# A change to a kernel

A Trainium2 kernel in Tile for eight cores. Each change is traced through the code before it is run; then its result is given, and at the end why.

## The inputs

From the reference program:

~~~python
kernel_name = 'mk_flamingo_gated_d1_seqx_r4_f5d297'
~~~

The reference program's inputs, by name, type and shape, before any split over the cores:

~~~text
x: bfloat16 [4, 512, 512]
ctx_512: bfloat16 [4, 512, 128]
g_xattn: bfloat16 [1]
g_ffn: bfloat16 [1]
L0_xattn_W: bfloat16 [1, 256]
L0_xattn_b: bfloat16 [1]
L0_ffn_w1: bfloat16 [1408, 512]
L0_ffn_w2: bfloat16 [1408, 512]
L0_ffn_w3: bfloat16 [512, 1408]
~~~

## The kernel

This version passes the check below.

~~~python
from concourse import bass, mybir
from concourse.replica_groups import get_cc_xor_peer_info
ACT = mybir.ActivationFunctionType
OP = mybir.AluOpType
AX = mybir.AxisListType
BF = mybir.dt.bfloat16
F32 = mybir.dt.float32
F16 = mybir.dt.float16
I16 = mybir.dt.int16
P = 128
D = 512
H = 1408
NJ = 11
NW = 1408 * 512
MAGIC = 1536.0
def input_shard_spec():
    return {
        "x": (("core_a", "core_b"), "hbm", None),
        "ctx_512": (("core_a", "core_b"), None, None),
        "L0_ffn_w1": (("core_a", "core_b", "hbm"), None),
        "L0_ffn_w2": (("core_a", "core_b", "hbm"), None),
        "L0_ffn_w3": (("core_a", "core_b", "hbm"), None),
    }
def kernel(tc, ins, outs):
    nc = tc.nc
    V, S, G, T, SP = nc.vector, nc.scalar, nc.gpsimd, nc.tensor, nc.sync
    out = outs[0]
    out_rows = out.rearrange("b s d -> (b s) d")
    groups = [list(range(8))]
    cgroups = [(0, 4), (4, 8), (8, 11)]
    from contextlib import ExitStack
    with ExitStack() as es:
        sb = es.enter_context(tc.sbuf_pool(name="sb", bufs=1))
        ps = es.enter_context(tc.psum_pool(name="ps", bufs=1))
        def st(shape, dt, name):
            return sb.tile(shape, dt, name=name)
        def dep(frm, to):
            tc.add_manual_dep(
                frm.ins, to.ins.name,
                mybir.DependencyInfo(mybir.DependencyClass.Sync, mybir.DependencyReason.DATA), reason="order",
            )
        xb = st([P, 2, D], BF, "xb")
        xv = ins["x"][0].rearrange("(t p) d -> p t d", p=P)
        ctxn = st([P, 4, P], BF, "ctxn")
        wn = [st([88, 2, D], BF, f"wn{i}") for i in range(2)]
        w3n = st([64, H], BF, "w3n")
        gsb = st([P, 3], BF, "gsb")
        wcol = st([P, 2], BF, "wcol")
        def bc1(nm):
            return ins[nm].rearrange("(a o) -> a o", a=1).partition_broadcast(P)
        for i in range(2):
            SP.dma_start(out=wn[i][:], in_=ins[f"L0_ffn_w{i + 1}"].rearrange("(a p) d -> p a d", p=88))
        SP.dma_start(out=w3n[:], in_=ins["L0_ffn_w3"][:, :])
        SP.dma_start(out=ctxn[:], in_=ins["ctx_512"][0].rearrange("(p q) c -> p q c", q=4))
        SP.dma_start(out=wcol[:], in_=ins["L0_xattn_W"][0].rearrange("(c p) -> p c", p=P))
        SP.dma_start(out=xb[:, 0, :], in_=xv[:, 0, :])
        SP.dma_start(out=xb[:, 1, :], in_=xv[:, 1, :])
        E_ = mybir.EngineType
        es.enter_context(tc.manual_schedule(engines={E_.PE, E_.DVE, E_.Activation, E_.Pool}))
        onesb = st([P, 512], BF, "onesb")
        V.memset(onesb[:], 1.0)
        idb = st([P, P], BF, "idb")
        G.affine_select(idb[:], onesb[:, 0:P], pattern=[[1, P]], compare_op=OP.is_equal, fill=0.0, base=0, channel_multiplier=-1)
        G.dma_start(out=gsb[:, 1:2], in_=bc1("g_xattn"))
        G.dma_start(out=gsb[:, 0:1], in_=bc1("L0_xattn_b"))
        G.dma_start(out=gsb[:, 2:3], in_=bc1("g_ffn"))
        warm = st([P, 2], F32, "warm")
        S.activation(warm[:, 0:1], onesb[:, 0:1], ACT.Silu)
        ones = st([P, P], F32, "ones")
        V.memset(ones[:], 1.0 / NW)
        nhalf = st([P, 1], F32, "nhalf")
        V.memset(nhalf[:], -0.5)
        nmag = st([P, 1], F32, "nmag")
        V.memset(nmag[:], -MAGIC)
        mag = st([P, 1], F32, "mag")
        V.memset(mag[:], MAGIC)
        idh = st([P, P], F16, "idh")
        wsum = st([P, 6], F32, "wsum")
        V.memset(wsum[:], 0.0)
        part = st([P, 6], F32, "part")
        sm = ps.tile([P, 512], F32, name="sm", tag="sm")
        def warmup(n):
            for i in range(n):
                T.matmul(sm[:, 64:512], onesb[:, 0:P], onesb[:, 0:448], start=True, stop=True)
        every = st([P, 8, 6], F32, "every")
        w1all = [st([P, 8, 4, n], BF, f"w1all{a}") for a, n in enumerate((64, 112))]
        w2all = [st([P, 8, 4, n], BF, f"w2all{a}") for a, n in enumerate((64, 112))]
        w3all = st([P, 8, NJ, 64], BF, "w3all")
        recv = [st([P, 7, n], BF, f"recv{i}") for i, n in enumerate((256, 256, 256, 256))]
        cc = es.enter_context(
            tc.collective(
                replica_groups=groups,
                shared_outs=[every[:], w1all[0][:], w1all[1][:], w2all[0][:], w2all[1][:], w3all[:]] + [r[:] for r in recv],
                sems=10,
            )
        )
        pidG = G.partition_id()
        hm = st([P, 2], F32, "hm")
        G.memset(hm[:], 0.0)
        G.memset(hm[:, bass.ds(pidG % 2, 1)], 1.0)
        c = st([P, 2, D], F32, "c")
        xq = st([P, 2, D], F16, "xq")
        xT = st([P, 2, 4, P], BF, "xT")
        stt = st([P, 2, 6], F32, "stt")
        sx = st([P, 2], F32, "sx")
        nmean = st([P, 1], F32, "nmean")
        mv = st([P, 2, 2], F32, "mv")
        rr = st([P, 2], F32, "rr")
        rr2_ = st([P, 2], F32, "rr2")
        xc = st([P, 2, D], F32, "xc")
        sc_ = st([P, 2, D], F32, "sc_")
        mx = st([P, 2], F32, "mx")
        isx = st([P, 2], F32, "isx")
        ss = st([P, 2], F32, "ss")
        nk = st([P, 2], F32, "nk")
        nm4 = st([P, 2], F32, "nm4")
        nmt = st([P, 2], F32, "nmt")
        junk = st([P, D], F32, "junk")
        s12 = st([P, 2, 2], F32, "s12")
        fl2 = st([P, 2], F32, "fl2")
        kk = st([P, 2], F32, "kk")
        wm = st([P, 3], F32, "wm")
        ws = st([P, 3], F32, "ws")
        tg = st([P, 2], F32, "tg")
        k3 = st([P, 1], F32, "k3")
        k4 = st([P, 1], F32, "k4")
        k3d = st([P, 1], F32, "k3d")
        th = st([P, 2, D], F32, "th")
        thm = st([P, 2], F32, "thm")
        c1k = st([P, 2, D], F32, "c1k")
        wq = [[st([P, 4, n], BF, f"wq{i}{a}") for a, n in enumerate((64, 112))] for i in range(2)]
        w3q = st([P, NJ * 64], BF, "w3q")
        wi = es.enter_context(tc.sbuf_pool(name="wi", bufs=4))
        def c1_(t):
            return slice(t, t + 1)
        def bn(t):
            V.bn_stats(stt[:, t, :], xb[:, t, :])
        def aggr(t):
            c1 = c1_(t)
            V.bn_aggr(mv[:, t, :], stt[:, t, :])
        def aggr2(t):
            c1 = c1_(t)
            if t == 0:
                V.tensor_scalar(rr[:, c1], mv[:, t, 1:2], 1e-5, None, op0=OP.add)
            else:
                G.tensor_scalar(rr[:, c1], sx[:, 1:2], 1.0 / D, 1e-5, op0=OP.mult, op1=OP.add)
            G.tensor_tensor(rr[:, c1], rr[:, c1], nhalf[:], op=OP.pow)
        def sum1():
            S.activation(junk[:], xb[:, 1, :], ACT.Copy, accum_out=sx[:, 0:1])
            G.tensor_scalar(nmean[:], sx[:, 0:1], -1.0 / D, 0.0, op0=OP.mult, op1=OP.add)
            G.tensor_scalar(mv[:, 1, 0:1], sx[:, 0:1], 1.0 / D, 0.0, op0=OP.mult, op1=OP.add)
        def sq1():
            S.activation(junk[:], xb[:, 1, :], ACT.Square, bias=nmean[:], accum_out=sx[:, 1:2])
        def rr2(t):
            c1 = c1_(t)
            (V, G)[t].tensor_scalar(rr2_[:, c1], rr[:, c1], k4[:], 1.0, op0=OP.mult, op1=OP.add)
        def nm4_(t):
            (V, G)[t].tensor_scalar(nm4[:, c1_(t)], mv[:, t, 0:1], k4[:], -1.0, op0=OP.mult, op1=OP.mult)
        def nmt_(t):
            (V, G)[t].tensor_scalar(nmt[:, c1_(t)], thm[:, c1_(t)], k3d[:], mv[:, t, 0:1], op0=OP.mult, op1=OP.subtract)
        def tanh(t):
            S.activation(th[:, t, :], psj[:], ACT.Tanh, bias=sib[:, t : t + 1], scale=0.5, accum_out=thm[:, t : t + 1])
        def shift(t):
            c1 = c1_(t)
            (V, G)[t].tensor_scalar(nk[:, c1], rr[:, c1], nm4[:, c1], nmt[:, c1], op0=OP.mult, op1=OP.add)
        def xcenter(t, a=0, b=D):
            S.activation(xc[:, t, a:b], xb[:, t, a:b], ACT.Identity, scale=rr2_[:, t : t + 1], bias=nk[:, t : t + 1])
        def cadd(t, a=0, b=D):
            V.scalar_tensor_tensor(c[:, t, a:b], th[:, t, a:b], k3[:], xc[:, t, a:b], op0=OP.mult, op1=OP.add)
        def csq(t):
            S.activation(junk[:], c[:, t, :], ACT.Square, accum_out=ss[:, c1_(t)])
        def cmax(t):
            V.tensor_reduce(mx[:, c1_(t)], c[:, t, :], axis=AX.X, op=OP.max, apply_absolute_value=True)
        def xinv(t):
            c1 = c1_(t)
            V.tensor_scalar(mx[:, c1], mx[:, c1], 3.1622777e-11, 1.0 / 127.0, op0=OP.max, op1=OP.mult)
        def xinv2(t):
            c1 = c1_(t)
            V.reciprocal(isx[:, c1], mx[:, c1])
        def xquant(t, a=0, b=D):
            V.tensor_scalar(xq[:, t, a:b], c[:, t, a:b], isx[:, c1_(t)], MAGIC, op0=OP.mult, op1=OP.add)
        def xtrans(t, k0=0, k1=4):
            tp = ps.tile([P, 1024], F16, name="b", tag="b", bufs=7)
            for k in range(k0, k1):
                T.transpose(tp[:, (k - k0) * P : (k - k0 + 1) * P], xq[:, t, k * P : (k + 1) * P], idh[:])
            return tp
        def xevac(t, tp, k0=0, k1=4, eng=V):
            dst = xT[:, t, k0:k1].rearrange("p k m -> p (k m)")
            if eng is S:
                S.activation(dst, tp[:, 0 : (k1 - k0) * P], ACT.Identity, bias=nmag[:])
                return
            V.tensor_scalar(dst, tp[:, 0 : (k1 - k0) * P], MAGIC, None, op0=OP.subtract)
        def xrms(t):
            c1 = c1_(t)
            V.tensor_scalar(ss[:, c1], ss[:, c1], (1.0 + 1e-6) / D, 1e-11, op0=OP.mult, op1=OP.add)
            G.tensor_tensor(ss[:, c1], ss[:, c1], nhalf[:], op=OP.pow)
        def xscales(t):
            c1 = c1_(t)
            V.tensor_scalar(s12[:, t, :], wm[:, 0:2], ss[:, c1], mx[:, c1], op0=OP.mult, op1=OP.mult)
        def xtail():
            for t in range(2):
                V.reciprocal(fl2[:, c1_(t)], s12[:, t, 1:2])
            for t in range(2):
                V.tensor_scalar(amx[:, t, 2:3], fl2[:, c1_(t)], 1e-8, None, op0=OP.mult)
            for t in range(2):
                V.tensor_scalar(kk[:, c1_(t)], nmt[:, c1_(t)], -1.0, k3[:], op0=OP.mult, op1=OP.add)
            for t in range(2):
                V.tensor_scalar(s22[:, c1_(t)], s12[:, t, 1:2], s12[:, t, 1:2], 1.0 / H, op0=OP.mult, op1=OP.mult)
            for t in range(2):
                V.tensor_scalar(ypre[:, c1_(t)], s12[:, t, 1:2], wm[:, 2:3], tg[:, 1:2], op0=OP.mult, op1=OP.mult)
            for t in range(2):
                G.tensor_scalar(c1k[:, t, :], c[:, t, :], kk[:, c1_(t)], 1.0, op0=OP.add, op1=OP.mult)
        gate = st([P, 2, H], F32, "gate")
        av = st([P, 2, H], F32, "av")
        amx = st([P, 2, 5], F32, "amx")
        asq = st([P, 2, 3], F32, "asq")
        junk2 = st([P, 512], F32, "junk2")
        pcs = [(0, 0, 8, 0, 64), (1, 0, 4, 64, 176), (1, 4, 8, 64, 176), (1, 4, 6, 64, 176), (1, 6, 8, 64, 176)]
        def uview(tile_, t, g):
            a, r0, r1, i0, i1 = pcs[g]
            return tile_[:, t, :].rearrange("p (r i) -> p r i", i=176)[:, r0:r1, i0:i1]
        def piece_mm(t, wall, g, mid=None):
            a, r0, r1, i0, i1 = pcs[g]
            n = (r1 - r0) * (i1 - i0)
            pu = ps.tile([P, 512], F32, name="b", tag="b", bufs=7)
            pv = pu[:, 0:n].rearrange("p (r i) -> p r i", r=r1 - r0)
            for k in range(4):
                if k == 3 and mid is not None:
                    mid()
                T.matmul(pv, xT[:, t, k, :], wall[a][:, r0:r1, k, :], start=(k == 0), stop=(k == 3))
            return pv
        def gmm(t, g):
            pv = piece_mm(t, w1all, g)
            S.activation(uview(gate, t, g), pv, ACT.Silu, scale=s12[:, t, 0:1])
        def umm(t, g, pv=None):
            pv = piece_mm(t, w2all, g) if pv is None else pv
            V.tensor_tensor(uview(av, t, g), pv, uview(gate, t, g), op=OP.mult)
        def umax(t, g):
            m = (0, 1, 3, 3, 4)[g]
            V.tensor_reduce(amx[:, t, m : m + 1], uview(av, t, g), axis=AX.XY, op=OP.max, apply_absolute_value=True)
        def usq(t, g):
            a, r0, r1, i0, i1 = pcs[g]
            jv = junk2[:, 0 : (r1 - r0) * (i1 - i0)].rearrange("p (r i) -> p r i", r=r1 - r0)
            S.activation(jv, uview(av, t, g), ACT.Square, accum_out=asq[:, t, g : g + 1])
        am = st([P, 2], F32, "am")
        ypre = st([P, 2], F32, "ypre")
        s3 = {}
        ia = st([P, 2], F32, "ia")
        sa = st([P, 2], F32, "sa")
        yy = st([P, 2], F32, "yy")
        aq = st([P, 2, H], F16, "aq")
        aT = st([P, 2, NJ, P], BF, "aT")
        ob = st([P, 2, D], BF, "ob")
        s22 = st([P, 2], F32, "s22")
        def mpre(t):
            V.tensor_reduce(am[:, c1_(t)], amx[:, t, 0 : 3 + t], axis=AX.X, op=OP.max)
        def mscale(t):
            c1 = c1_(t)
            V.tensor_scalar(am[:, c1], amx[:, t, 3 + t : 4 + t], am[:, c1], 1.0 / 127.0, op0=OP.max, op1=OP.mult)
            V.reciprocal(ia[:, c1], am[:, c1])
        def bquant(a, b, eng):
            mquant(1, (a, b), eng)
        def mquant(t, gi, eng):
            a, b = gi if isinstance(gi, tuple) else cgroups[gi]
            sl = slice(a * P, b * P)
            if eng is S:
                S.activation(aq[:, t, sl], av[:, t, sl], ACT.Identity, scale=ia[:, c1_(t)], bias=mag[:])
            else:
                eng.tensor_scalar(aq[:, t, sl], av[:, t, sl], ia[:, c1_(t)], MAGIC, op0=OP.mult, op1=OP.add)
        def mtr(t, gi):
            a, b = cgroups[gi]
            tp = ps.tile([P, 1024], F16, name="b", tag="b", bufs=7)
            for j in range(a, b):
                T.transpose(tp[:, (j - a) * P : (j - a + 1) * P], aq[:, t, j * P : (j + 1) * P], idh[:])
            return tp
        def mevac(t, gi, tp, eng):
            a, b = cgroups[gi]
            n = (b - a) * P
            dst = aT[:, t, a:b].rearrange("p j m -> p (j m)")
            if eng is V:
                V.tensor_scalar(dst, tp[:, 0:n], MAGIC, None, op0=OP.subtract)
            else:
                S.activation(dst, tp[:, 0:n], ACT.Identity, bias=nmag[:])
        def mout(t, between=None):
            c1 = c1_(t)
            V.tensor_reduce(sa[:, c1], asq[:, t, :], axis=AX.X, op=OP.add)
            if between is not None:
                between()
            V.tensor_scalar(sa[:, c1], sa[:, c1], s22[:, c1], 1e-6, op0=OP.mult, op1=OP.add)
            G.tensor_tensor(sa[:, c1], sa[:, c1], nhalf[:], op=OP.pow)
        def myy(t):
            c1 = c1_(t)
            V.tensor_scalar(yy[:, c1], am[:, c1], ypre[:, c1], sa[:, c1], op0=OP.mult, op1=OP.mult)
        rsplit = {None: (0, 8), 0: (0, 4), 1: (4, 8), 2: (4, 6), 3: (6, 8)}
        def stage3mm(t, gi, h=None):
            rs = slice(*rsplit[h])
            if gi == 0:
                s3[t, h] = ps.tile([P, 512], F32, name="b", tag="b", bufs=7)
            w = 64 * (rs.stop - rs.start)
            a, b = cgroups[gi]
            for j in range(a, b):
                T.matmul(
                    s3[t, h][:, 0:w].rearrange("p (r d) -> p r d", d=64), aT[:, t, j, :], w3all[:, rs, j, :],
                    start=(j == 0), stop=(j == NJ - 1),
                )
        def fin(t, h=None):
            cs = slice(64 * rsplit[h][0], 64 * rsplit[h][1])
            V.scalar_tensor_tensor(
                ob[:, t, cs], s3[t, h][:, 0 : cs.stop - cs.start], yy[:, c1_(t)], c1k[:, t, cs], op0=OP.mult, op1=OP.add
            )
        def gather(i, t, c0, c1):
            rv = recv[i]
            S.dma_start(out=out_rows[t * P : (t + 1) * P, c0:c1], in_=ob[:, t, c0:c1])
            for arm in tc.SwitchCoreId([mybir.EngineType.Pool, mybir.EngineType.SP], n=256):
                me = arm.logical % 8
                if me != 0:
                    peer = get_cc_xor_peer_info(arm.logical, me, node_id_4=arm.node_id_4)
                    cc.remote_dma(
                        rv[:, me - 1, :], ob[:, t, c0:c1], remote_sem=cc.sems[6 + i],
                        pid=peer.peer_pid, routing_id=peer.peer_routing_id, dma_engine_mask=peer.peer_dma_mask,
                    )
                else:
                    cc.wait_entry_barrier(synchronizes=[])
                    total = 0
                    for r in range(1, 8):
                        back = get_cc_xor_peer_info(arm.logical + r, r, node_id_4=arm.node_id_4)
                        total += bin(back.peer_dma_mask).count("1")
                    cc.wait_inc(cc.sems[6 + i], total, acquire=[rv[:]])
                    dst = out_rows.rearrange("(r h p) d -> p r h d", r=8, h=2)
                    SP.dma_start(out=dst[:, 1:8, t, c0:c1], in_=rv[:])
        def tile_tp(dt=BF):
            return ps.tile([P, 1024], dt, name="b", tag="b", bufs=7)
        def w12_tr(i):
            tp = tile_tp()
            for a in range(2):
                for k in range(4):
                    o = k * 176 + a * 88
                    T.transpose(tp[:, o : o + 88], wn[i][:, a, k * P : (k + 1) * P], idb[0:88, 0:88])
            return tp
        wps = [None, None]
        qa = {}
        def wq1(i, a, eng=V):
            i0, i1 = ((0, 64), (64, 176))[a]
            n = i1 - i0
            q = wi.tile([P, 1024], I16, name="q", tag="q")
            qa[i, a] = q[:, 0 : 4 * n].rearrange("p (k i) -> p k i", k=4)
            src = wps[i][:, 0:704].rearrange("p (k i) -> p k i", k=4)[:, :, i0:i1]
            if eng is V:
                V.tensor_scalar(qa[i, a], src, ws[:, i : i + 1], None, op0=OP.mult)
            else:
                S.activation(qa[i, a], src, ACT.Copy, scale=ws[:, i : i + 1])
        def wq2(i, a, eng=V):
            eng.tensor_scalar(wq[i][a][:], qa[i, a], 1.0, -1.0, op0=OP.min, op1=OP.max)
        def wsend(i, a):
            dst = (w1all, w2all)[i][a]
            sem = cc.sems[1 + 2 * i + a]
            n = cc.remote_dma_broadcast_einops(
                dst[:].rearrange("p r k i -> p r (k i)"), wq[i][a][:].rearrange("p k i -> p (k i)"), remote_sem=sem,
                repeat="R p f -> S p R f",
            )
            cc.wait_inc(sem, n, acquire=[dst[:]])
        wjunk = st([P, 1024], BF, "wjunk")
        warmup(8)
        for i in range(2):
            S.activation(wjunk[0:88, 0:512], wn[i][:, 0, :], ACT.Abs, accum_out=wsum[0:88, 2 * i : 2 * i + 1])
            V.tensor_reduce(wsum[0:88, 2 * i + 1 : 2 * i + 2], wn[i][:, 1, :], axis=AX.X, op=OP.add, apply_absolute_value=True)
        S.activation(wjunk[0:64, 0:704], w3n[:, 0:704], ACT.Abs, accum_out=wsum[0:64, 4:5])
        V.tensor_reduce(wsum[0:64, 5:6], w3n[:, 704:1408], axis=AX.X, op=OP.add, apply_absolute_value=True)
        wjb = st([P, P], BF, "wjb")
        wcm = st([P, 2], BF, "wcm")
        G.tensor_scalar(wjb[:], onesb[:, 0:P], wcol[:, 1:2], 0.0, op0=OP.mult, op1=OP.add)
        G.tensor_scalar(wcm[:], hm[:], wcol[:, 0:1], 0.0, op0=OP.mult, op1=OP.add)
        ct = tile_tp()
        for q in range(4):
            T.transpose(ct[:, q * P : (q + 1) * P], ctxn[:, q, :], idb[:])
        T.matmul(sm[:, 0:6], ones[:], wsum[:], start=True, stop=True)
        V.tensor_copy(part[:], sm[:, 0:6])
        inc = cc.remote_dma_broadcast_einops(every[:], part[:], remote_sem=cc.sems[0], repeat="R p f -> S p R f")
        cc.wait_inc(cc.sems[0], inc, acquire=[every[:]])
        ctT = st([P, 4 * P], BF, "ctT")
        S.activation(
            ctT[:].rearrange("p (m q) -> p q m", q=4), ct[:, 0 : 4 * P].rearrange("p (q m) -> p q m", q=4), ACT.Copy
        )
        S.activation(tg[:, 0:1], gsb[:, 1:2], ACT.Tanh)
        sum1()
        sib = st([P, 2], F32, "sib")
        for t in range(2):
            for h in range(2):
                T.matmul(
                    sm[:, 8 + t : 9 + t], ctT[:, (2 * h + t) * P : (2 * h + t + 1) * P], wcm[:, h : h + 1],
                    start=(h == 0), stop=(h == 1),
                )
        psj = ps.tile([P, 512], F32, name="b", tag="b", bufs=7)
        T.matmul(psj[:], wjb[:], ctT[:], start=True, stop=True)
        wps[0] = w12_tr(0)
        wps[1] = w12_tr(1)
        bn(0)
        V.tensor_scalar(sib[:], sm[:, 8:10], gsb[:, 0:1], 0.5, op0=OP.add, op1=OP.mult)
        aggr(0)
        V.tensor_scalar(k4[:], tg[:, 0:1], 0.4, None, op0=OP.mult)
        V.tensor_scalar(k3d[:], tg[:, 0:1], -0.3 / D, None, op0=OP.mult)
        aggr2(0)
        nm4_(0)
        V.tensor_scalar(k3[:], tg[:, 0:1], 0.3, None, op0=OP.mult)
        V.tensor_copy(idh[:], idb[:])
        tanh(0)
        sq1()
        V.tensor_reduce(wm[:], every[:].rearrange("p r (f e) -> p f r e", e=2), axis=AX.XY, op=OP.add)
        nmt_(0)
        rr2(0)
        V.tensor_scalar(wm[:], wm[:], 1e-5, None, op0=OP.max)
        shift(0)
        V.reciprocal(ws[:], wm[:])
        aggr2(1)
        wq1(0, 0)
        wq2(0, 0)
        wsend(0, 0)
        rr2(1)
        nm4_(1)
        xcenter(0, 0, 256)
        xcenter(0, 256, 512)
        t3 = tile_tp()
        for j in range(NJ):
            T.transpose(t3[:, j * 64 : (j + 1) * 64], w3n[:, j * P : (j + 1) * P], idb[0:64, 0:64])
        tanh(1)
        wq1(1, 0, S)
        cadd(0, 0, 256)
        cadd(0, 256, 512)
        wq1(0, 1, S)
        nmt_(1)
        shift(1)
        cmax(0)
        wq2(1, 0)
        wsend(1, 0)
        xinv(0)
        xinv2(0)
        xcenter(1)
        csq(0)
        warmup(15)
        xquant(0, 0, 256)
        txa = xtrans(0, 0, 2)
        xquant(0, 256, 512)
        txb = xtrans(0, 2, 4)
        wq2(0, 1)
        wsend(0, 1)
        warmup(2)
        xevac(0, txa, 0, 2)
        xevac(0, txb, 2, 4, S)
        wq1(1, 1, S)
        cadd(1)
        xrms(0)
        cmax(1)
        csq(1)
        xinv(1)
        wq2(1, 1)
        wsend(1, 1)
        xinv2(1)
        xscales(0)
        gmm(0, 0)
        w3i = wi.tile([P, 1024], I16, name="q", tag="q")
        S.activation(w3i[:, 0 : NJ * 64], t3[:, 0 : NJ * 64], ACT.Copy, scale=ws[:, 2:3])
        txs = []
        def tx1a():
            xquant(1, 0, 256)
            txs.append(xtrans(1, 0, 2))
        u00 = piece_mm(0, w2all, 0, tx1a)
        xquant(1, 256, 512)
        txs.append(xtrans(1, 2, 4))
        xrms(1)
        xevac(1, txs[0], 0, 2)
        xevac(1, txs[1], 2, 4)
        xscales(1)
        V.tensor_scalar(w3q[:], w3i[:, 0 : NJ * 64], 1.0, -1.0, op0=OP.min, op1=OP.max)
        i3 = cc.remote_dma_broadcast_einops(
            w3all[:].rearrange("p r j d -> p r (j d)"), w3q[:], remote_sem=cc.sems[5], repeat="R p f -> S p R f"
        )
        cc.wait_inc(cc.sems[5], i3, acquire=[w3all[:]])
        umm(0, 0, u00)
        gmm(1, 0)
        umax(0, 0)
        S.activation(tg[:, 1:2], gsb[:, 2:3], ACT.Tanh)
        usq(0, 0)
        xtail()
        umm(1, 0)
        umax(1, 0)
        gmm(0, 1)
        gmm(0, 2)
        usq(1, 0)
        umm(0, 1)
        umax(0, 1)
        umm(0, 2)
        mpre(0)
        umax(0, 2)
        usq(0, 1)
        usq(0, 2)
        gmm(1, 1)
        mscale(0)
        mquant(0, 0, V)
        mquant(0, 1, S)
        mquant(0, 2, G)
        mout(0)
        gmm(1, 2)
        umm(1, 1)
        umax(1, 1)
        umm(1, 3)
        ta = [mtr(0, 0), mtr(0, 1)]
        umm(1, 4)
        ta.append(mtr(0, 2))
        for gi in range(3):
            mevac(0, gi, ta[gi], S)
        umax(1, 3)
        umax(1, 4)
        mpre(1)
        mscale(1)
        usq(1, 1)
        myy(0)
        for gi in range(3):
            stage3mm(0, gi, 0)
        bquant(0, 5, V)
        bquant(5, 8, S)
        usq(1, 2)
        bquant(8, 11, G)
        fin(0, 0)
        gather(0, 0, 0, 256)
        stage3mm(0, 0, 1)
        stage3mm(0, 1, 1)
        tb = [mtr(1, gi) for gi in range(3)]
        mevac(1, 0, tb[0], V)
        mevac(1, 1, tb[1], S)
        stage3mm(0, 2, 1)
        mevac(1, 2, tb[2], V)
        mout(1, lambda: fin(0, 1))
        gather(1, 0, 256, 512)
        myy(1)
        for gi in range(3):
            stage3mm(1, gi, 0)
        for h in (2, 3):
            for gi in range(3):
                stage3mm(1, gi, h)
        fin(1, 0)
        gather(2, 1, 0, 256)
        fin(1, 2)
        fin(1, 3)
        gather(3, 1, 256, 512)
~~~

## The check

Each version is built for the chip and then run in the instruction-level simulator with its race detector on. The run must end, and the outputs must be finite and agree with the reference within bounds. A version can fail by a data race, a semaphore race, a deadlock, NaN or inf, wrong values, a read of memory that it has not written, or a refusal by the build. The simulator fills memory that was never written with NaN and refuses most reads of bytes that still belong to an earlier tile. Tile gives a tile its slot at its first write; tiles of one tag take their slots in the order in which the code first writes them, while other ready work may be reordered; a deadlock over slots is found when the kernel is built.

## Change 1, to the kernel above

~~~diff
--- before.py
+++ after.py
@@ -43,14 +43,15 @@
         xv = ins["x"][0].rearrange("(t p) d -> p t d", p=P)
         ctxn = st([P, 4, P], BF, "ctxn")
         wn = [st([88, 2, D], BF, f"wn{i}") for i in range(2)]
-        w3n = st([64, H], BF, "w3n")
+        w3n = st([P, 704], BF, "w3n")
         gsb = st([P, 3], BF, "gsb")
         wcol = st([P, 2], BF, "wcol")
         def bc1(nm):
             return ins[nm].rearrange("(a o) -> a o", a=1).partition_broadcast(P)
         for i in range(2):
             SP.dma_start(out=wn[i][:], in_=ins[f"L0_ffn_w{i + 1}"].rearrange("(a p) d -> p a d", p=88))
-        SP.dma_start(out=w3n[:], in_=ins["L0_ffn_w3"][:, :])
+        for a in range(2):
+            SP.dma_start(out=w3n[64 * a : 64 * a + 64, :], in_=ins["L0_ffn_w3"][:, 704 * a : 704 * a + 704])
         SP.dma_start(out=ctxn[:], in_=ins["ctx_512"][0].rearrange("(p q) c -> p q c", q=4))
         SP.dma_start(out=wcol[:], in_=ins["L0_xattn_W"][0].rearrange("(c p) -> p c", p=P))
         SP.dma_start(out=xb[:, 0, :], in_=xv[:, 0, :])
@@ -364,8 +365,8 @@
         for i in range(2):
             S.activation(wjunk[0:88, 0:512], wn[i][:, 0, :], ACT.Abs, accum_out=wsum[0:88, 2 * i : 2 * i + 1])
             V.tensor_reduce(wsum[0:88, 2 * i + 1 : 2 * i + 2], wn[i][:, 1, :], axis=AX.X, op=OP.add, apply_absolute_value=True)
-        S.activation(wjunk[0:64, 0:704], w3n[:, 0:704], ACT.Abs, accum_out=wsum[0:64, 4:5])
-        V.tensor_reduce(wsum[0:64, 5:6], w3n[:, 704:1408], axis=AX.X, op=OP.add, apply_absolute_value=True)
+        S.activation(wjunk[:, 0:352], w3n[:, 0:352], ACT.Abs, accum_out=wsum[:, 4:5])
+        V.tensor_reduce(wsum[:, 5:6], w3n[:, 352:704], axis=AX.X, op=OP.add, apply_absolute_value=True)
         wjb = st([P, P], BF, "wjb")
         wcm = st([P, 2], BF, "wcm")
         G.tensor_scalar(wjb[:], onesb[:, 0:P], wcol[:, 1:2], 0.0, op0=OP.mult, op1=OP.add)
@@ -421,7 +422,13 @@
         xcenter(0, 256, 512)
         t3 = tile_tp()
         for j in range(NJ):
-            T.transpose(t3[:, j * 64 : (j + 1) * 64], w3n[:, j * P : (j + 1) * P], idb[0:64, 0:64])
+            for a in range(2):
+                b0, b1 = max(j * P, 704 * a), min(j * P + P, 704 * a + 704)
+                if b0 < b1:
+                    hs = slice(64 * a, 64 * a + 64)
+                    T.transpose(
+                        t3[b0 - j * P : b1 - j * P, j * 64 : (j + 1) * 64], w3n[hs, b0 - 704 * a : b1 - 704 * a], idb[hs, hs]
+                    )
         tanh(1)
         wq1(1, 0, S)
         cadd(0, 0, 256)
@@ -435,21 +442,21 @@
         xinv(0)
         xinv2(0)
         xcenter(1)
-        csq(0)
         warmup(15)
         xquant(0, 0, 256)
         txa = xtrans(0, 0, 2)
+        wq2(0, 1)
+        wsend(0, 1)
         xquant(0, 256, 512)
         txb = xtrans(0, 2, 4)
-        wq2(0, 1)
-        wsend(0, 1)
-        warmup(2)
-        xevac(0, txa, 0, 2)
+        warmup(1)
+        xevac(0, txa, 0, 2, S)
         xevac(0, txb, 2, 4, S)
+        csq(0)
         wq1(1, 1, S)
         cadd(1)
+        cmax(1)
         xrms(0)
-        cmax(1)
         csq(1)
         xinv(1)
         wq2(1, 1)
@@ -529,8 +536,10 @@
         mevac(1, 1, tb[1], S)
         stage3mm(0, 2, 1)
         mevac(1, 2, tb[2], V)
-        mout(1, lambda: fin(0, 1))
-        gather(1, 0, 256, 512)
+        def fin01():
+            fin(0, 1)
+            gather(1, 0, 256, 512)
+        mout(1, fin01)
         myy(1)
         for gi in range(3):
             stage3mm(1, gi, 0)
~~~

### Trace

1. Hunks in order.
 - `w3n` becomes `[P, 704]`: column half `a` of w3 sits on partitions `64a..64a+63`, loaded by two SP DMAs.
 - The w3 abs-sums cover 128 partitions and 352 columns each, into `wsum[:, 4:5]` and `wsum[:, 5:6]`.
 - The `t3` transposes take partition half `a`, with `idb[hs, hs]`, into `t3`, which is one tag "b" bank.
 - `csq(0)` moves behind the two `xevac` calls, and `wq2(0, 1)`/`wsend(0, 1)` move between the `xquant` halves.
 - `warmup(2)` becomes `warmup(1)`, `xevac(0, txa, ...)` goes to ScalarE, and `xrms(0)` moves behind `cmax(1)`.
 - `gather(1, ...)` moves into the `between` callback of `mout(1, ...)`.

2. Loads. For a=0, `w3n[0:64, :]` takes w3 columns 0..703. For a=1, `w3n[64:128, :]` takes columns 704..1407. Together they write all 128 × 704 elements, so no reader meets an unwritten byte.

3. Sums. Does `wsum` still total every |w3|? Columns 0..351 on 128 partitions go to column 4, and 352..703 to column 5. That is 128·704 = 90112 = 64·1408 elements. The reduction `T.matmul(sm[:, 0:6], ones[:], wsum[:], ...)` adds all 128 partitions, and `p r (f e) -> p f r e` pairs columns 4 and 5. `wjunk[:, 0:352]` fits in `[P, 1024]`. `V.memset(wsum[:], 0.0)` comes earlier and Tile tracks it. The value is the same apart from rounding order.

4. Transpose indices by hand.
 - j=0: a=0 gives b0=0, b1=128, so `t3[0:128, 0:64]` from `w3n[0:64, 0:128]`. a=1 gives b0=704, b1=128, skipped.
 - j=4: a=0 gives 512..640, output on 128 partitions.
 - j=5: a=0 gives 640..704, so `t3[0:64, 320:384]` from `w3n[0:64, 640:704]`. a=1 gives 704..768, so `t3[64:128, 320:384]` from `w3n[64:128, 0:64]`.
 - j=6: a=1 gives 768..896, from `w3n[64:128, 64:192]`.
 - j=10: a=1 gives 1280..1408, from `w3n[64:128, 576:704]`.

 Every element of `t3[:, 0:704]` is written, and `t3[p, 64j+d]` holds w3[d, 128j+p]. `idb[64:128, 64:128]` is a 64 × 64 identity on the same partitions as the data. Contraction matches at K=64, and the starts 0 and 64 are legal. Runs of 64 bf16 are even and 4-byte aligned. Values are right if the writes land.

5. Can those transposes overlap in the bank? `t3` is `[P, 1024]` BF, 2048 bytes, so it is exactly one PSUM bank. Before the change every input started at partition 0, so all used the upper row tile. Now j=0..4 and the first half of j=5 use row tile 0, while the second half of j=5 and j=6..10 use row tile 64. The Trainium skill (PSUM) says that different row tiles are not able to access one PSUM bank at the same time, and that software must synchronise them. It also says that two TensorE writes from different row tiles raise the collision error.

6. Is anything ordering them? The adjacent pair at j=5 is K=64 at rows 0..63 into partitions 0..63, then K=64 at rows 64..127 into partitions 64..127. They occupy disjoint parts of the array, and nothing in the loop stands between them: no `dep(...)`, no read by another engine, no second tile. Tile gives two TensorE instructions queue order only, which does not cover row tiles. The Trainium skill (TensorE) describes matmuls on different row groups running concurrently, with starts about 4 ns apart. In-order start and end therefore does not keep the accesses apart.

7. Does the quadrant split close it? The measured collision is per bank × quadrant and within one tiling mode, and the j=5 halves write quadrants 0–1 and 2–3. That would spare this pair under the narrower rule. The first half of j=5 and j=6 do share quadrants 0–1 across row tiles, and j=4 and the second half of j=5 share quadrants 2–3. Those pairs differ in output width, 64 against 128, so the measured statement about one tiling mode does not cover them plainly. The quoted vendor rule forbids the whole bank. No printed line closes the question.

8. `csq(0)` moved. ScalarE order is now `xcenter(1)`, `xevac` a, `xevac` b, `csq(0)`, `wq1(1, 1, S)`. The evacuations wait on PE transposes, which wait on VectorE `xquant`. VectorE there does `xquant` a, `wq2(0, 1)`, `xquant` b. `wq2(0, 1)` needs `wq1(0, 1, S)`, earlier on ScalarE. `cadd(1)` needs `xcenter(1)`, also earlier. `xrms(0)` reads `ss[:, 0:1]` after `csq(0)` is written in code order, and `xscales(0)` still follows. No cycle appears.

9. `xevac(0, txa, 0, 2, S)`: `Identity` with `bias=nmag[:]`, 256 columns, reading fp16 PSUM and writing bf16 SBUF. ScalarE may read any dtype from PSUM, and `V.memset(nmag[:], -MAGIC)` precedes it.

10. Slots. Tag "b" first writes stay `ct`, `psj`, two `wps`, `t3`, `txa`, `txb`, which are seven. `gmm(0, 0)` takes the slot of `ct`, already read into `ctT`. Tag "q" allocation order is unchanged: the fifth, `w3i`, follows `wq2(0, 0)`.

11. `wsend` order remains (0,0), (1,0), (0,1), (1,1), each on its own semaphore.

12. `gather(1, ...)` inside `fin01` follows `fin(0, 1)`, which writes `ob[:, 0, 256:512]`. It now precedes the `sa` scale and the Pool `pow`. Could a Pool wait on core 0 then hang? Its `sems[7]` increments come from the other cores' `gather(1, ...)`, which depend on their own `fin(0, 1)` and on broadcasts already sent. Nothing there needs core 0's later `pow`, so no cycle forms.

13. Weighing. Sums, indices, slots and reordered waits all close. The one place left open is `t3`: TensorE writes from row tiles 0 and 64 into a single bank with queue order alone. The forecast is a PSUM bank conflict at the j=5 transposes, reported as a race. Doubt remains because of the disjoint quadrants and the change of tile width.

Verdict before the run: it fails with a data race (chance of passing: 42 in 100).

### Result

The version failed with a data race.

~~~text
concourse.bass_interp.WorkerRaceCondition: Worker process crashed during simulation: 1 (exit code 1), 2 (exit code 1), 3 (exit code 1), 4 (exit code 1), 5 (exit code 1), 6 (exit code 1), 7 (exit code 1), 8 (exit code 1)
Worker 1 raised bass_rust.PsumBankConflict: PSUM bank conflict (core 0): PE WRITE(b_297) and the earlier PE WRITE(b_297) both use PSUM bank 5, partitions 0-31, and nothing orders them: the earlier instruction is PE instruction #77 and engine PE is only synchronized with PE instructions through #25. PSUM collision: two Tensor Engine matmuls from different row tiles (stationary operands at SBUF partitions 0 and 64, tiling mode 64x128) write the same PSUM bank quadrant (partitions 0-127 and 0-127) without ordering. The PE array runs different row tiles of one tiling mode concurrently; on trn2 thi [cut]
Prior Instruction I-302 :  PE Matmult out=[dt.bfloat16@b_297_set+256:[[1024, 128], [1, 64]]] in=[dt.bfloat16@idb_119_set:[[128, 64], [1, 64]], dt.bfloat16@w3n_104_set+512:[[704, 64], [1, 128]]] start_tensor_calc=True stop_tensor_calc=True is_transpose=True tile_size=(64, 128) tile_position=(0, 0) ldweights=False  layer=timed_kernel
Current Instruction I-305 :  PE Matmult out=[dt.bfloat16@b_297_set+384:[[1024, 128], [1, 64]]] in=[dt.bfloat16@idb_119_set+8256:[[128, 64], [1, 64]], dt.bfloat16@w3n_104_set+45120:[[704, 64], [1, 128]]] start_tensor_calc=True stop_tensor_calc=True is_transpose=True tile_size=(64, 128) tile_position=(64, 0) ldweights=False  layer=timed_kernel
Prior Instruction Traceback:
File "kernel.py", line 429, in kernel
T.transpose(
Current Instruction Traceback:
File "kernel.py", line 429, in kernel
~~~

## Trying a fix

Steps 5 and 6 found this: I-302 (j=4, row tile 0) and I-305 (j=6, row tile 64), both in mode 64x128, write bank 5 of `b_297` with nothing ordering them. Each row tile needs its own PSUM tile.

~~~diff
--- before.py
+++ after.py
@@ -421,5 +421,5 @@
         xcenter(0, 0, 256)
         xcenter(0, 256, 512)
-        t3 = tile_tp()
+        t3 = [tile_tp(), tile_tp()]
         for j in range(NJ):
             for a in range(2):
@@ -428,5 +428,5 @@
                     hs = slice(64 * a, 64 * a + 64)
                     T.transpose(
-                        t3[b0 - j * P : b1 - j * P, j * 64 : (j + 1) * 64], w3n[hs, b0 - 704 * a : b1 - 704 * a], idb[hs, hs]
+                        t3[a][b0 - j * P : b1 - j * P, j * 64 : (j + 1) * 64], w3n[hs, b0 - 704 * a : b1 - 704 * a], idb[hs, hs]
                     )
         tanh(1)
@@ -466,5 +466,6 @@
         gmm(0, 0)
         w3i = wi.tile([P, 1024], I16, name="q", tag="q")
-        S.activation(w3i[:, 0 : NJ * 64], t3[:, 0 : NJ * 64], ACT.Copy, scale=ws[:, 2:3])
+        for a, p0, p1, o0, o1 in ((0, 0, P, 0, 320), (0, 0, 64, 320, 384), (1, 64, P, 320, 384), (1, 0, P, 384, 704)):
+            S.activation(w3i[p0:p1, o0:o1], t3[a][p0:p1, o0:o1], ACT.Copy, scale=ws[p0:p1, 2:3])
         txs = []
         def tx1a():
~~~

Each bank now receives one row tile only, and the four copies read exactly the written regions, 704 columns on 128 partitions. The risk is the extra "b" tile: `txb` now reuses the slot of `ct`, and `gmm(0, 0)` that of `psj`. All their readers come earlier in code, so no slot deadlock is expected. A fault hidden behind the race remains possible. Chance of passing: 87 in 100.

The patched version passed the check.

The run confirms that one PSUM tile per row tile cures the fault and that the shifted slots fit; the patched version was not run on a chip. The cause's "needs its own PSUM tile" is too strong: an ordering between the two j=5 transposes would also serve, untested. The patch gives up one "b" slot for a while and turns one ScalarE copy into four.

## Why change 1 failed

The deciding rule stands in the message and in the Trainium skill (PSUM): different row tiles of one tiling mode may not write one bank quadrant at the same time, and software must order them. Before the change `w3n` was `[64, H]`, so every transpose started at partition 0.

Whether a chip would be harmed too is open (not run): the skill measured error 1004 for matmuls from different row tiles of one tiling mode into one bank × quadrant. Whether the j=5 transposes between the pair separate them there was not tried.

The trace in hindsight. Steps 5 and 6 decided it. Step 13 is false where it forecasts the conflict "at the j=5 transposes": the reported pair is j=4 and j=6. Step 7 weighed only pairs involving j=5, whose widths differ or whose quadrants are disjoint, and so kept a doubt. It missed that j=4 and j=6 both have 128-partition outputs, one tiling mode and all four quadrants in common, so the measured rule covers their tiles, and its "No printed line closes the question" is false. The result settles that doubt for the checker. Step 12 speaks of a Pool wait for `sems[7]`, which is not there: `cc.wait_inc` as called here executes nothing and holds no engine, and later accesses of `recv[1]` wait for the count. Its conclusion stands. The patched version passed, so no second fault was hidden behind the first.

To carry over. When a change splits a TensorE operand over partition halves, list every pair of transposes or matmuls into one PSUM tile, not only neighbours. Two with different row tiles, in one tiling mode and with a shared bank and quadrant, need ordering or separate banks or quadrants; the collision was measured for that case, and the vendor's rule as quoted covers the whole bank.
